# A change to a kernel

A Trainium2 kernel in raw Bass. Each change is traced through the code before it is run; then its result is given, and at the end why.

## The kernel

This version passes the check below. Parts that the changes do not touch are left out, as marked.

~~~python
import concourse.bass as bass
from concourse import mybir
from contextlib import ExitStack
F32 = mybir.dt.float32
F16 = mybir.dt.float16
BF16 = mybir.dt.bfloat16
I32 = mybir.dt.int32
U32 = mybir.dt.uint32
ALU = mybir.AluOpType
ACT = mybir.ActivationFunctionType
X_AXIS = mybir.AxisListType.X
P = 128
EPS = 1e-5
def gated_cross_attention_then_routed_ffn(nc, x, ctx_in, ind, g_attn, g_ffn, wq, wk, wv, wo,
                                          wr, br, w1, b1, w2, b2, out):
    B, NQ, D = x.shape
    KEYS = ctx_in.shape[1]
    HD = 64
    H = wq.shape[1] // HD
    NE, _, F = w1.shape
    DK = D // P
    FC = F // P
    PAIRS = H // 2
    HK = H * KEYS
    KC = -(-HK // P)
    HKP = KC * P
    T = B * NQ // P
    assert B == 2 and D == 256 and T == 16 and F == 1024 and NE == 8
    HPB = 512 // KEYS
    BANKS = [(h0, min(HPB, H - h0)) for h0 in range(0, H, HPB)]
    NB = len(BANKS)
    PPB = HPB // 2
    SC_A = 64.0
    SC_P = 1024.0
    SC_VW = 16.0
    SC_W1 = 64.0
    SC_W2 = 256.0
    NTOK = B * NQ
    CAP = NTOK + P
    NT = (NTOK + NE * (P - 1)) // P
    ROWS = 4
    RW = D + 4
    PAD_ID = 4095.0
    rowbuf = nc.dram_tensor("rowbuf", (NE * CAP + P, RW), F32, kind="Internal").ap()
    PK = 2 * KEYS
    spans = [[(a, c * P - a * PK) for a in range(PAIRS) if -P < c * P - a * PK < PK] for c in range(KC)]
    OFF = -min(o for chunk in spans for _, o in chunk)
    WID = OFF + P + max(o for chunk in spans for _, o in chunk)
    outf = out.rearrange("b n d -> (b n) d")
    FLAG = 5
    ctx = ExitStack()
    with ctx:
        def sb(name, shape, dt):
            return ctx.enter_context(nc.sbuf_tensor(name, shape, dt))
        def sem(name):
            return ctx.enter_context(nc.semaphore(name))
        WE = 2 * F
        WALL = sb("WALL", [P, NE, 4, WE], F16)
        wflat = WALL[:, :, :, :].rearrange("p e q n -> p (e q n)")
        EXP = 4 * WE
        def early(expert, n, off=0):
            a = expert * EXP + 2 * off
            return wflat[:, a:a + 2 * n].bitcast(F32)
        NBD = PAIRS * B * 2 * KEYS
# ... lines 65 to 71 left out
        wk_s = early(4, DK * H * HD).rearrange("p (k n) -> p k n", k=DK)
# ... lines 73 to 102 left out
        rstd1 = sb("rstd1", [P, T], F32)
        nhalf = sb("nhalf", [P, T], F32)
        bst1 = sb("bst1", [P, T, 6], F32)
        bst = sb("bst", [P, 6], F32)
# ... lines 107 to 125 left out
        jrow = sb("jrow", [P, NT, NE], F32)
        ecap = sb("ecap", [P, NE], F32)
        tA = sb("tA", [P, NT * NE], F32)
        tB = sb("tB", [P, NT * NE], F32)
        nt_e = sb("nt_e", [P, NE], F32)
        cum_e = sb("cum_e", [P, NE], F32)
        ej = sb("ej", [P, NT], F32)
        sj = sb("sj", [P, NT], F32)
        kj = sb("kj", [P, NT], F32)
        vj = sb("vj", [P, NT], F32)
        etab = sb("etab", [P, NT], I32)
        rtab = sb("rtab", [P, NT], I32)
        ptab = sb("ptab", [P, NE], I32)
        ppos = sb("ppos", [P, NE], I32)
        lane = sb("lane", [P, 1], F32)
        GROUP = 4
        DIGITS = GROUP + 2
        QP = -(-(NT + FLAG) // GROUP)
        assert NE ** DIGITS < 2 ** 24
        epad = sb("epad", [P, GROUP * QP + DIGITS], F32)
        qacc = sb("qacc", [P, 2, QP], F32)
        qtab = sb("qtab", [P, QP], I32)
        sc1 = ctx.enter_context(nc.sbuf_tensor("padrow", [P, RW], F32))
        inner = ExitStack()
        def sbi(name, shape, dt):
            return inner.enter_context(nc.sbuf_tensor(name, shape, dt))
        xth = sbi("xth", [P, DK, T * P], F16)
# ... lines 153 to 171 left out
        yb = sbi("yb", [P, D], F32)
        yt = sbi("yt", [P, D], F32)
        yo = sbi("yo", [P, 2, D], F32)
        inner.close()
        ps = [ctx.enter_context(nc.psum_tensor(f"ps{i}", [P, 512], F32)) for i in range(8)]
        S = ps[0:NB]
        PT = ps[3:6]
        O = ps[6]
        R = ps[7]
        RT, RS, RP = R[:, 0:D], R[:, D:D + NE], O[:, D:D + NE]
        CPB = 4
        PTB = [(c0, min(CPB, KC - c0)) for c0 in range(0, KC, CPB)]
        ld_ctx, ld_wk, ld_wv, ld_wq, ld_wo = (sem(n) for n in ("ld_ctx", "ld_wk", "ld_wv", "ld_wq", "ld_wo"))
        ld_x = [sem("ld_x0"), sem("ld_x1")]
        ld_small = sem("ld_small")
        ld_b1 = sem("ld_b1")
        consts = sem("consts")
        passed = sem("passed")
        const_id = sem("const_id")
        bd_zero = sem("bd_zero")
        filled = sem("filled")
        act_out = sem("act_out")
        dve_out = sem("dve_out")
        gate_ok = sem("gate_ok")
        vsc_ok = sem("vsc_ok")
# ... lines 197 to 237 left out
        s_ct = sem("s_ct")
        row_free = [sem(f"row_free{r}") for r in range(ROWS)]
        ld_xr = [sem("ld_xr0"), sem("ld_xr1")]
        w_in = [sem("w_in0"), sem("w_in1")]
        w_hi = sem("w_hi")
        w_lo = sem("w_lo")
        pad0 = sem("pad0")
        padded = sem("padded")
        pool_padded = sem("pool_padded")
        ld_b2 = sem("ld_b2")
        tab = sem("tab")
        tabs_ok = sem("tabs_ok")
        n_ok = sem("n_ok")
        ld_ra = [sem("ld_ra0"), sem("ld_ra1")]
        ld_rb = [sem("ld_rb0"), sem("ld_rb1")]
        f_xn = sem("f_xn")
        f_xt = sem("f_xt")
        f_xh = sem("f_xh")
        f_xl = sem("f_xl")
        f_h = sem("f_h")
        f_ge = sem("f_ge")
        f_hh = sem("f_hh")
        f_hl = sem("f_hl")
        f_y = sem("f_y")
        f_t1 = sem("f_t1")
# ... lines 263 to 267 left out
        NCONSTS = 13
        def wait(eng, s, v):
            if not isinstance(v, int) or v > 0:
                eng.wait_ge(s, v)
        def wait_apart(eng, s, v):
            wait(eng, s, v)
            eng.sem_inc(passed, 1)
        LAG = 4
        PEEL = 8
        def steps(eng, body):
            for s in range(PEEL):
                body(s, s % ROWS)
            with eng.Fori(PEEL // ROWS, T // ROWS) as q:
                for r in range(ROWS):
                    body(ROWS * q + r, r)
            for s in range(T, T + LAG):
                body(s, s % ROWS)
        VWF = KC // 2
        VW_STEPS = {0: range(0, 3), 1: range(3, VWF)}
        def vw_parts(s):
            return [(B - 1, i, i, ps[6 + i % 2]) for i in VW_STEPS.get(s, ())] if isinstance(s, int) else []
        def vw_at(i, b):
            return [v[:, b, 2 * i:2 * i + 2, :].rearrange("p c d -> p (c d)") for v in (vwh, vwl)]
        def has(s, lag):
            return not isinstance(s, int) or 0 <= s - lag < T
        FPEEL = 12
        def fsteps(eng, body):
            for s in range(FPEEL):
                body(s, s % GROUP)
            with eng.Fori(FPEEL // GROUP, NT // GROUP) as q:
                for r in range(GROUP):
                    body(GROUP * q + r, r)
            for s in range(NT - NT % GROUP, NT + FLAG):
                body(s, s % GROUP)
        PAD_SPLIT = (3, 6)
        FIRST = 4
        def fhas(s, lag):
            return not isinstance(s, int) or 0 <= s - lag < NT
        NP = 2 * NE
        AT_STEP = {1: 0, 2: 1, 3: 2, 4: 3, 16: 4, 17: 5, 18: 6, 19: 7}
        BETWEEN = range(len(AT_STEP), len(AT_STEP) + 0)
        AT_FSTEP = {p - BETWEEN.stop + 3: p for p in range(BETWEEN.stop, NP)}
        assert max(AT_FSTEP) < FPEEL
        def load_piece(p):
            if p >= 2:
                nc.sync.wait_ge(w_hi, p - 1)
                nc.sync.wait_ge(w_lo, p - 1)
            if p % 2 == 0:
                src, dst = w1[p // 2].rearrange("(k p) n -> p k n", p=P), stage[:, 0, :].rearrange(
                    "p (k n) -> p k n", k=DK)
            else:
                src, dst = w2[p // 2].rearrange("(c p) d -> p c d", p=P), stage[:, 1, :].rearrange(
                    "p (c d) -> p c d", c=FC)
            nc.sync.dma_start(dst, src).then_inc(w_in[p % 2], 16)
        def halves(p):
            place = WALL[:, p // 2, 2 * (p % 2):2 * (p % 2) + 2, :].rearrange("p q n -> p (q n)")
            if p % 2 == 0:
                return place[:, 0:WE], place[:, WE:2 * WE], stage[:, 0, :]
            place = place.rearrange("p (c q d) -> p c q d", q=2, d=D)
            return place[:, :, 0, :], place[:, :, 1, :], stage[:, 1, :].rearrange("p (c d) -> p c d", d=D)
        def high_of_piece(p):
            nc.scalar.wait_ge(w_in[p % 2], 16 * (p // 2 + 1))
            hi, _, src = halves(p)
            nc.scalar.activation(hi, src, ACT.Copy, scale=(SC_W1, SC_W2)[p % 2]).then_inc(w_hi, 1)
        def low_of_piece(p):
            nc.vector.wait_ge(w_hi, p + 1)
            hi, lo, src = halves(p)
            nc.vector.scalar_tensor_tensor(lo, src, (SC_W1, SC_W2)[p % 2], hi, ALU.mult, ALU.subtract)\
                .then_inc(w_lo, 1)
        fills = [("ctxT", 0, "D")]
        fills += [("k", g, "D") for g in range(NB)]
        fills += [("wqT", g, "AD"[g % 2]) for g in range(4)]
        fills += [("b1", 0, "D")]
        fills += [("a", (b, k, g), "D") for b in range(B) for k in range(DK) for g in range(NB)]
        fills += [("v", g, "D") for g in range(NB)]
        fills += [("x", g, "D") for g in range(T // 2)]
        fills += [("vw", (b, i), "D") for b in range(B - 1) for i in range(KC // 2)]
        released = []
        n_rel = {"A": 0, "D": 0}
        for kind, _, who in fills:
            n_rel[who] += 1
            released.append((who, n_rel[who]))
        hi_done = sem("hi_done")
        his = {}
        for n, (kind, _, _) in enumerate(fills):
            if kind in ("a", "x", "vw"):
                his[n] = len(his) + 1
        of_kind = {}
        for n, (kind, arg, _) in enumerate(fills):
            of_kind.setdefault(kind, []).append(n)
        LN1_AT = (of_kind["a"][5], of_kind["a"][11])
        def emptied(eng, n):
            who, v = released[n]
            eng.wait_ge(act_out if who == "A" else dve_out, v)
        def all_emptied(eng, kind):
            for who in "AD":
                v = max([released[n][1] for n in of_kind[kind] if released[n][0] == who], default=0)
                if v:
                    eng.wait_ge(act_out if who == "A" else dve_out, v)
        @block.sync
        def _(sp):
            sp.dma_start(ctx_s[:, :, :], ctx_in.rearrange("b k d -> k b d")).then_inc(ld_ctx, 16)
            sp.dma_start(wk_s, wk.rearrange("(k p) n -> p k n", p=P)).then_inc(ld_wk, 16)
            xv = x.rearrange("b (n p) d -> p n b d", p=P)
            xa = xall.rearrange("p (n b) d -> p n b d", b=B)
            sp.dma_start(wq_s, wq.rearrange("(k p) n -> p k n", p=P)).then_inc(ld_wq, 16)
            for i in range(2):
                for b in range(B):
                    sp.dma_start(xa[:, i * T // 4:(i + 1) * T // 4, b, :],
                                 xv[:, i * T // 4:(i + 1) * T // 4, b, :]).then_inc(ld_x[i], 16)
            sp.dma_start(wv_s, wv.rearrange("(k p) n -> p k n", p=P)).then_inc(ld_wv, 16)
            sp.dma_start(wo_s, wo.rearrange("(a p) d -> p a d", p=P)).then_inc(ld_wo, 16)
            sp.wait_ge(filled, len(fills))
            for p in range(BETWEEN.start):
                load_piece(p)
            sp.wait_ge(pad0, 1)
            sp.dma_start(rowbuf[NE * CAP:NE * CAP + P, :], sc1[:, :]).then_inc(padded, 16)
            sp.wait_ge(tabs_ok, 1)
            with sp.Fori(0, PAD_SPLIT[0]) as e:
                r = sp.value_load(ptab[0:1, bass.ds(e, 1)], min_val=0, max_val=NE * CAP)
                sp.dma_start(rowbuf[bass.ds(r, P), :], sc1[:, :]).then_inc(padded, 16)
            for p in BETWEEN:
                load_piece(p)
            sp.wait_ge(padded, 16 * (PAD_SPLIT[1] + 1))
            sp.wait_ge(pool_padded, 16 * (NE - PAD_SPLIT[1]))
            for i in range(ROWS):
                sp.wait_ge(row_free[i], 16 * (T // ROWS))
            def load_rows(t, buf, sems):
                r = sp.value_load(rtab[0:1, bass.ds(t, 1)], min_val=0, max_val=NE * CAP)
                sp.dma_start(buf, rowbuf[bass.ds(r, P), :]).then_inc(sems, 16)
            for t in range(FIRST):
                wait(sp, f_xn, t - 1)
                load_rows(t, ra[:, t % 2, :], ld_ra[t % 2])
            sp.wait_ge(s_pv, T)
            sp.dma_start(b2t[:, :, :].rearrange("p e d -> p (e d)"),
                         b2.rearrange("e d -> (e d)").unsqueeze(0).to_broadcast([P, NE * D])).then_inc(ld_b2, 16)
            for p in range(BETWEEN.stop, BETWEEN.stop + 2):
                load_piece(p)
            def fbody(s, quad):
                par = quad % 2
                if not isinstance(s, int) or FIRST <= s + 1 < NT:
                    wait(sp, f_xn, s)
                    load_rows(s + 1, ra[:, 1 - par, :], ld_ra[1 - par])
                if fhas(s, 4):
                    t = s - 4
                    wait(sp, f_yo, t - 1)
                    wait(sp, f_id, t - 1)
                    load_rows(t, rb[:, par, :], ld_rb[par])
                if isinstance(s, int) and s in AT_FSTEP and AT_FSTEP[s] + 2 < NP:
                    load_piece(AT_FSTEP[s] + 2)
            fsteps(sp, fbody)
        @block.gpsimd
        def _(pool):
# ... lines 421 to 431 left out
            pool.memset(seen[:, :], 0.0).then_inc(consts, 1)
            pool.memset(nhalf[:, :], -0.5).then_inc(consts, 1)
            pool.memset(epad[:, :], 0.0).then_inc(consts, 1)
            iota = lambda dst, pattern, base, cm: pool.iota(
# ... lines 436 to 439 left out
            iota(jrow[:, :, :], [[1, NT], [0, NE]], 0, 0)
            iota(ecap[:, :], [[CAP, NE]], 0, 0)
            iota(lane[:, :], [[0, 1]], 0, 1)
            for r in range(ROWS):
                pool.iota(row[:, r, D + 2:D + 3], [[0, 1]], base=(r % B) * NQ + (r // B - ROWS // B) * P,
# ... lines 445 to 452 left out
            pool.wait_ge(ln1_ve, 1)
            pool.tensor_tensor(rstd1[:, 0:T // 2], rstd1[:, 0:T // 2], nhalf[:, 0:T // 2], ALU.pow)\
                .then_inc(ln1_rs, 1)
            pool.wait_ge(ln1_ve, 2)
            pool.tensor_tensor(rstd1[:, T // 2:T], rstd1[:, T // 2:T], nhalf[:, T // 2:T], ALU.pow)\
                .then_inc(ln1_rs, 1)
            def body(s, quad):
                par = quad % 2
                if has(s, 3):
                    pool.wait_ge(s_ve, s - 3 + 1)
                    pool.tensor_tensor(row[:, (quad + 1) % ROWS, D:D + 1], ve2[:, :], nhalf[:, 0:1], ALU.pow).then_inc(s_rs, 1)
                if has(s, 0):
                    pool.wait_ge(s_rz, s + 1)
                    pv = probs[:, par, 0:HK].rearrange("p (h k) -> p h k", h=H)
                    pool.tensor_tensor(pv, pv, rz[:, par, :].unsqueeze(2).to_broadcast([P, H, KEYS]),
                                       ALU.mult).then_inc(s_nm, 1)
                if has(s, 4):
                    wait_apart(pool, s_po, s - 4 + 1)
                    pool.indirect_dma_start(rowbuf[:, :], bass.IndirectOffsetOnAxis(pos[:, quad, :], 0),
                                            row[:, quad, :], None).then_inc(row_free[quad], 16)
            steps(pool, body)
            pool.wait_ge(tabs_ok, 1)
            for e in range(PAD_SPLIT[1], NE):
                pool.indirect_dma_start(rowbuf[:, :], bass.IndirectOffsetOnAxis(ppos[:, e:e + 1], 0),
                                        sc1[:, :], None).then_inc(pool_padded, 16)
            def fbody(s, quad):
                par = quad % 2
                if fhas(s, 2):
                    t = s - 2
                    pool.wait_ge(f_hh, t + 1)
                    wait(pool, f_y, t - 1)
                    pool.tensor_tensor(hl[:, par, :, :], hid[:, par, :, :], hh[:, par, :, :],
                                       ALU.subtract).then_inc(f_hl, 1)
                if fhas(s, 5):
                    pool.wait_ge(f_id, s - 5 + 1)
                    pool.wait_ge(f_yo, s - 5 + 1)
                    pool.sem_inc(passed, 1)
                    pool.indirect_dma_start(outf[:, :], bass.IndirectOffsetOnAxis(ids[:, 1 - par, :], 0),
                                            yo[:, 1 - par, :], None, bounds_check=NTOK - 1,
                                            oob_is_err=False).then_inc(f_sc[1 - par], 16)
# ... lines 493 to 496 left out
        def _(act):
# ... lines 498 to 505 left out
            act.activation(gates[:, 2:4], gates[:, 0:2], ACT.Tanh).then_inc(gate_ok, 1)
            for n, (kind, arg, who) in enumerate(fills):
                bank = ps[n % 8]
                if kind == "k" or kind == "v":
                    pass
                elif kind == "wqT" and who == "A":
                    act.wait_ge(filled, n + 1)
                    act.activation(wqT[:, 2 * arg:2 * arg + 2, :].rearrange("p a d -> p (a d)"),
                                   bank[:, :], ACT.Copy).then_inc(act_out, 1)
                elif kind == "a":
                    b, k, g = arg
                    h0, nh = BANKS[g]
                    act.wait_ge(filled, n + 1)
                    act.activation(ah[:, b, k, h0 * KEYS:(h0 + nh) * KEYS], bank[:, 0:nh * KEYS],
                                   ACT.Copy, scale=SC_A / HD ** 0.5).then_inc(hi_done, 1)
                elif kind == "x":
                    act.wait_ge(filled, n + 1)
                    act.activation(xth[:, :, 2 * arg * P:(2 * arg + 2) * P],
                                   bank[:, :].rearrange("p (k m) -> p k m", k=DK), ACT.Copy).then_inc(hi_done, 1)
                elif kind == "vw":
                    b, i = arg
                    act.wait_ge(filled, n + 1)
                    act.activation(vwh[:, b, 2 * i:2 * i + 2, :].rearrange("p c d -> p (c d)"), bank[:, :],
                                   ACT.Copy).then_inc(hi_done, 1)
                for half, at in enumerate(LN1_AT):
                    if n == at:
                        act.wait_ge(ln1_nr, half + 1)
# ... lines 533 to 535 left out
            def body(s, quad):
                par = quad % 2
                if has(s, 0):
                    wait(act, s_pt, NB * (s - 1))
                    wait(act, s_rz, s - 1)
                    for g, (h0, nh) in enumerate(BANKS):
                        act.wait_ge(s_nb, NB * s + g + 1)
                        for h in range(h0, h0 + nh):
# ... lines 544 to 547 left out
                        ins.then_inc(s_ex, 1)
                        for b, i, n, bank in vw_parts(s)[g:(g + 1 if g < NB - 1 else VWF)]:
                            act.wait_ge(vw_full, n + 1)
                            act.activation(vw_at(i, b)[0], bank[:, :], ACT.Copy).then_inc(vw_hi, 1)
                if has(s, 2):
                    t = s - 2
                    wait(act, s_x2, t - 1)
                    bt = par
                    if isinstance(s, int):
                        src = x[bt, (t // 2) * P:(t // 2 + 1) * P, :]
                    else:
                        src = x[bt, bass.ds((t - bt) * (P // 2), P), :]
                    act.dma_start(xr[:, par, :], src).then_inc(ld_xr[par], 16)
                if has(s, 1):
                    t = s - 1
                    wait(act, s_pv, t - 1)
                    for g, (c0, n) in enumerate(PTB):
                        act.wait_ge(s_pt, NB * t + g + 1)
                        act.activation(pth[:, 1 - par, c0:c0 + n, :].rearrange("p c m -> p (c m)"),
                                       PT[g][:, 0:n * P], ACT.Copy, scale=SC_P).then_inc(s_ph, 1)
                if isinstance(s, int) and s in AT_STEP and s < T:
                    high_of_piece(AT_STEP[s])
                if has(s, 3):
                    act.wait_ge(s_t2, s - 3 + 1)
                    wait(act, s_ro, s - 3)
                    act.activation(xt2[:, :, :].rearrange("p k m -> p (k m)"), RT, ACT.Copy).then_inc(s_tc, 1)
                if isinstance(s, int) and s in AT_STEP and s >= T:
                    if s == T:
                        act.wait_ge(s_sc, NB * T)
                        act.wait_ge(s_pt, NB * T)
                    high_of_piece(AT_STEP[s])
            steps(act, body)
            act.wait_ge(pad0, 1)
            act.wait_ge(tabs_ok, 1)
            with act.Fori(*PAD_SPLIT) as e:
                r = act.value_load(ptab[0:1, bass.ds(e, 1)], min_val=0, max_val=NE * CAP)
                act.dma_start(rowbuf[bass.ds(r, P), :], sc1[:, :]).then_inc(padded, 16)
            for p in BETWEEN:
                high_of_piece(p)
            def fbody(s, quad):
                par = quad % 2
                if fhas(s, 1):
                    t = s - 1
                    act.wait_ge(f_xt, t + 1)
                    wait(act, f_h, 2 * (t - 1))
                    act.activation(fxh[:, 1 - par, :, :].rearrange("p k m -> p (k m)"), ps[1 - par][:, 0:D],
                                   ACT.Copy).then_inc(f_xh, 1)
                if fhas(s, 2):
                    t = s - 2
                    e = act.value_load(etab[0:1, bass.ds(t, 1)], min_val=0, max_val=NE - 1)
                    wait(act, f_hl, t - 1)
                    for g in range(2):
                        act.wait_ge(f_h, 2 * t + g + 1)
                        for c in range(FC // 2):
                            cc = g * FC // 2 + c
                            ins = act.activation(hid[:, par, cc, :], ps[2 + 2 * par + g][:, c * P:(c + 1) * P],
                                                 ACT.Gelu, bias=b1c[:, bass.ds(e * FC + cc, 1)],
                                                 scale=1.0 / SC_W1)
                        ins.then_inc(f_ge, 1)
                if isinstance(s, int) and s in AT_FSTEP:
                    high_of_piece(AT_FSTEP[s])
            fsteps(act, fbody)
        @block.tensor
        def _(pe):
            pe.wait_ge(consts, NCONSTS)
            for n, (kind, arg, who) in enumerate(fills):
                bank = ps[n % 8]
                if n >= 8:
                    emptied(pe, n - 8)
                if kind == "ctxT":
                    pe.wait_ge(ld_ctx, 16)
                    for k in range(DK):
                        for b in range(B):
                            c = (k * B + b) * KEYS
                            ins = pe.transpose(bank[:, c:c + KEYS], ctx_s[:, b, k * P:(k + 1) * P],
                                               ident[0:KEYS, 0:KEYS])
                elif kind in "kv":
                    if arg == 0:
                        emptied(pe, of_kind["ctxT"][0])
                        pe.wait_ge(ld_wk if kind == "k" else ld_wv, 16)
                    w = wk_s if kind == "k" else wv_s
                    pairs = range(arg * PPB, min((arg + 1) * PPB, PAIRS))
                    for i, a in enumerate(pairs):
                        for k in range(DK):
                            ins = pe.matmul(bank[:, i * B * KEYS:(i + 1) * B * KEYS],
                                            w[:, k, a * P:(a + 1) * P], ctxT[:, k, :],
                                            start=(k == 0), stop=(k == DK - 1))
                elif kind == "wqT":
                    if arg == 0:
                        pe.wait_ge(ld_wq, 16)
                    for i in range(2):
                        for k in range(DK):
                            a = 2 * arg + i
                            ins = pe.transpose(bank[:, (i * DK + k) * P:(i * DK + k + 1) * P],
                                               wq_s[:, k, a * P:(a + 1) * P], ident[:, :])
                elif kind == "b1":
                    pe.wait_ge(ld_b1, 16)
                    ins = pe.transpose(bank[:, 0:NE * FC], b1r[:, :], ident[0:NE * FC, 0:NE * FC])
                elif kind == "a":
                    b, k, g = arg
                    if n == of_kind["a"][0]:
                        all_emptied(pe, "wqT")
                        all_emptied(pe, "k")
                    for i, a in enumerate(range(g * PPB, min((g + 1) * PPB, PAIRS))):
                        ins = pe.matmul(bank[:, i * 2 * KEYS:(i + 1) * 2 * KEYS], wqT[:, a, k * P:(k + 1) * P],
                                        kbd[:, a, b, :, :].rearrange("p j k -> p (j k)"), start=True, stop=True)
                elif kind == "x":
                    pe.wait_ge(ln1_xn, 2 * arg + 2)
                    for k in range(DK):
                        for i in range(2):
                            ins = pe.transpose(bank[:, (k * 2 + i) * P:(k * 2 + i + 1) * P],
                                               xn[:, 2 * arg + i, k * P:(k + 1) * P], ident[:, :])
                elif kind == "vw":
                    b, a = arg
                    if n == of_kind["vw"][0]:
                        all_emptied(pe, "v")
                        pe.wait_ge(ld_wo, 16)
                    for j in range(2):
                        chunk = spans[2 * a + j]
                        for i, (pair, o) in enumerate(chunk):
                            ins = pe.matmul(bank[:, j * D:(j + 1) * D], vb[b][:, pair, OFF + o:OFF + o + P],
                                            wo_s[:, pair, :], start=(i == 0), stop=(i == len(chunk) - 1))
# ... lines 670 to 672 left out
            def router(s):
                if has(s, 4):
                    t = s - 4
                    pe.wait_ge(s_tc, t + 1)
                    for k in range(DK):
                        ins = pe.matmul(RS, xt2[:, k, :], wr_s[:, k, :], start=(k == 0), stop=(k == DK - 1))
                    ins.then_inc(s_ro, 1)
            def body(s, quad):
# ... lines 681 to 726 left out
                if has(s, 4):
                    t = s - 4
                    pe.wait_ge(s_oh, t + 1)
                    pe.matmul(RP, upper[:, :], onehot[:, :], start=True, stop=False)
                    pe.matmul(RP, ones[:, :], seen[:, :], start=False, stop=True).then_inc(s_px, 1)
                if has(s, 3):
                    t = s - 3
# ... lines 734 to 738 left out
            pe.wait_ge(s_ct, T)
            pe.matmul(RP, ones[:, :], seen[:, :], start=True, stop=True).then_inc(n_ok, 1)
            pe.wait_ge(tabs_ok, 1)
            packed = [None]
            def part_of(e, at, n):
                return wflat[:, at:at + (NE - 1) * EXP + n][:, bass.ds(e * EXP, n)]
            def fbody(s, quad):
                par = quad % 2
                if quad == 0:
                    group = s // GROUP
                    packed[0] = pe.value_load(qtab[0:1, bass.ds(group, 1)], min_val=0,
                                              max_val=NE ** DIGITS - 1)
                def e_of(digit):
                    return packed[0] // NE ** digit % NE
                if fhas(s, 1):
                    t = s - 1
                    pe.wait_ge(f_xn, t + 1)
                    wait(pe, f_xl, t - 1)
                    for k in range(DK):
                        ins = pe.transpose(ps[1 - par][:, k * P:(k + 1) * P], xnf[:, 1 - par, k * P:(k + 1) * P],
                                           ident[:, :])
                    ins.then_inc(f_xt, 1)
                if fhas(s, 4):
                    t = s - 4
                    e_out = e_of(quad)
                    if isinstance(s, int) and s < FPEEL:
                        pe.wait_ge(w_lo, 2 * e_out + 2)
                    pe.wait_ge(f_hl, t + 1)
                    wait(pe, f_yo, t - 1)
                if fhas(s, 2):
                    t = s - 2
                    e_in = e_of(2 + quad)
                    if isinstance(s, int) and s < FPEEL:
                        pe.wait_ge(w_lo, 2 * e_in + 1)
                    pe.wait_ge(f_xl, t + 1)
                    wait(pe, f_ge, 2 * (t - 1))
                for c in range(FC):
                    if fhas(s, 2):
                        hb = ps[2 + 2 * par + c // (FC // 2)]
                        dst = hb[:, (c % (FC // 2)) * P:(c % (FC // 2) + 1) * P]
                        for k in range(DK):
                            for i, (q, r) in enumerate(((0, fxh), (0, fxl), (1, fxh))):
                                ins = pe.matmul(dst, part_of(e_in, q * WE + k * F + c * P, P),
                                                r[:, par, k, :],
                                                start=(k == 0 and i == 0), stop=(k == DK - 1 and i == 2))
                        if c % (FC // 2) == FC // 2 - 1:
                            ins.then_inc(f_h, 1)
                    if fhas(s, 4):
                        at = 2 * WE + c * 2 * D
                        wide = (ps[6 + par][:, :], hh[:, par, c, :], 2 * D)
                        narrow = (ps[6 + par][:, 0:D], hl[:, par, c, :], D)
                        for i, (dst, l, n) in enumerate((wide, narrow) if c < FC - 1 else (narrow, wide)):
                            ins = pe.matmul(dst, l, part_of(e_out, at, n), start=(c == 0 and i == 0),
                                            stop=(c == FC - 1 and i == 1))
                        if c == FC - 1:
                            ins.then_inc(f_y, 1)
                if isinstance(s, int) and s == FPEEL - 1:
                    pe.wait_ge(w_lo, NP)
            fsteps(pe, fbody)
        @block.vector
        def _(dve):
# ... lines 800 to 853 left out
            def statistics(half):
                h = slice(half * T // 2, (half + 1) * T // 2)
                dve.wait_ge(ld_x[half], 32)
                for t in range(h.start, h.stop):
                    dve.bn_stats(bst1[:, t, :], xall[:, t, :]).then_inc(ln1_st, 1)
                for t in range(h.start, h.stop):
                    dve.wait_ge(ln1_st, t + 1)
                    dve.bn_aggr(mv[:, t, :], bst1[:, t, :]).then_inc(ln1_mv, 1)
                dve.wait_ge(ln1_mv, h.stop)
                dve.tensor_scalar(rstd1[:, h], mv[:, h, 1], EPS, None, ALU.add).then_inc(ln1_ve, 1)
            def shift(half):
                h = slice(half * T // 2, (half + 1) * T // 2)
                dve.wait_ge(ln1_rs, half + 1)
                dve.scalar_tensor_tensor(nmr1[:, h], mv[:, h, 0], -1.0, rstd1[:, h], ALU.mult, ALU.mult)\
                    .then_inc(ln1_nr, 1)
            statistics(0)
            dve.wait_ge(gate_ok, 1)
            dve.tensor_scalar(vsc[:, :, :].rearrange("p b k -> p (b k)"), ind_b[:, :], gates[:, 2:3], SC_VW,
                              ALU.mult, ALU.mult).then_inc(vsc_ok, 1)
            for i, n in enumerate(of_kind["a"]):
                if i == 2:
# ... lines 875 to 885 left out
            def body(s, quad):
                par = quad % 2
                t3, t4, other, r3 = s - 3, s - 4, 1 - par, (quad + 1) % ROWS
                def largest(g):
                    h0, nh = BANKS[g]
                    dve.wait_ge(s_sc, NB * s + g + 1)
                    dve.tensor_reduce(mx[:, h0:h0 + nh],
                                      S[g][:, 0:nh * KEYS].rearrange("p (h k) -> p h k", k=KEYS),
                                      X_AXIS, ALU.max).then_inc(s_mx, 1)
                def negated(g):
                    h0, nh = BANKS[g]
                    dve.wait_ge(s_mx, NB * s + g + 1)
                    dve.tensor_scalar(nb[:, h0:h0 + nh], mx[:, h0:h0 + nh], -1.0 / SC_A, None, ALU.mult)\
                        .then_inc(s_nb, 1)
# ... lines 900 to 906 left out
                if has(s, 3):
# ... lines 908 to 910 left out
                    dve.scalar_tensor_tensor(row[:, r3, 0:D], O[:, 0:D], 1.0 / (SC_P * SC_VW), xr[:, other, :],
                                             ALU.mult, ALU.add).then_inc(s_x2, 1)
                if has(s, 0):
                    largest(NB - 1)
                if has(s, 4):
                    dve.wait_ge(s_ro, t4 + 1)
                    dve.tensor_tensor(sc8[:, :], RS, br_b[:, :], ALU.add).then_inc(s_sb, 1)
                if has(s, 0):
                    negated(NB - 1)
# ... lines 920 to 925 left out
                if has(s, 3):
                    dve.tensor_scalar(row[:, r3, D + 2:D + 3], row[:, r3, D + 2:D + 3], float(ROWS // B * P), None,
                                      ALU.add).then_inc(ids_ok, 1)
                if has(s, 4):
                    dve.wait_ge(s_ix, t4 + 1)
# ... lines 931 to 940 left out
                    dve.bn_aggr(mv2[:, :], bst[:, :]).then_inc(s_ag, 1)
                if has(s, 3):
                    dve.wait_ge(s_ag, t3 + 1)
                    dve.tensor_scalar(ve2[:, :], mv2[:, 1:2], EPS, None, ALU.add).then_inc(s_ve, 1)
                if has(s, 3):
                    dve.wait_ge(s_rs, t3 + 1)
                    dve.scalar_tensor_tensor(row[:, r3, D + 1:D + 2], mv2[:, 0:1], -1.0, row[:, r3, D:D + 1],
                                             ALU.mult, ALU.mult).then_inc(s_nr, 1)
                    wait(dve, s_t2, t3)
                    dve.wait_ge(s_nr, t3 + 1)
                    dve.tensor_scalar(xn2[:, :], row[:, r3, 0:D], row[:, r3, D:D + 1], row[:, r3, D + 1:D + 2],
                                      ALU.mult, ALU.add).then_inc(s_xn, 1)
                if isinstance(s, int) and s - 1 in AT_STEP and s < T:
                    low_of_piece(AT_STEP[s - 1])
                for b, i, n, bank in vw_parts(s):
                    dve.wait_ge(vw_hi, n + 1)
                    hi, lo = vw_at(i, b)
                    dve.tensor_tensor(lo, bank[:, :], hi, ALU.subtract).then_inc(vw_lo, 1)
                if has(s, 0):
                    dve.wait_ge(s_ex, NB * (s + 1))
                    dve.reciprocal(rz[:, par, :], z[:, par, :]).then_inc(s_rz, 1)
                if has(s, 4):
                    dve.wait_ge(s_px, t4 + 1)
                    dve.tensor_tensor_reduce(junk8[:, :], onehot[:, :], RP, 1.0, 0.0, ALU.mult, ALU.add,
                                             rank[:, :]).then_inc(s_rk, 1)
                    dve.tensor_tensor(seen[:, :], seen[:, :], onehot[:, :], ALU.add).then_inc(s_ct, 1)
                    dve.wait_ge(s_rk, t4 + 1)
                    dve.scalar_tensor_tensor(pos[:, quad, :], idxf[:, :], float(CAP), rank[:, :],
                                             ALU.mult, ALU.add).then_inc(s_po, 1)
                if has(s, 1):
                    t = s - 1
                    for g, (c0, n) in enumerate(PTB):
                        dve.wait_ge(s_ph, NB * t + g + 1)
                        dve.scalar_tensor_tensor(ptl[:, other, c0:c0 + n, :].rearrange("p c m -> p (c m)"),
                                                 PT[g][:, 0:n * P], SC_P,
                                                 pth[:, other, c0:c0 + n, :].rearrange("p c m -> p (c m)"),
                                                 ALU.mult, ALU.subtract).then_inc(s_pl, 1)
                if isinstance(s, int) and s - 1 in AT_STEP and T < s < T + LAG - 1:
                    low_of_piece(AT_STEP[s - 1])
            steps(dve, body)
            tabn = [0]
            def link(ins):
                tabn[0] += 1
                ins.then_inc(tab, 1)
                dve.wait_ge(tab, tabn[0])
            dve.wait_ge(n_ok, 1)
            v = lambda t, a, b: t[:, 0:a * b].rearrange("p (a b) -> p a b", a=a)
            link(dve.tensor_tensor(v(tA, NE, T), RP.unsqueeze(2).to_broadcast([P, NE, T]), k128[:, :, :],
                                   ALU.is_gt))
            dve.tensor_tensor(ptab[:, :], RP, ecap[:, :], ALU.add)
            dve.scalar_tensor_tensor(ppos[:, :], RP, lane[:, 0:1], ecap[:, :], ALU.add, ALU.add)
            link(dve.tensor_reduce(nt_e[:, :], v(tA, NE, T), X_AXIS, ALU.add))
            link(dve.tensor_tensor(v(tA, NE, NE), nt_e[:, :].unsqueeze(1).to_broadcast([P, NE, NE]),
                                   incl[:, :, :], ALU.mult))
            link(dve.tensor_reduce(cum_e[:, :], v(tA, NE, NE), X_AXIS, ALU.add))
            link(dve.tensor_tensor(v(tA, NT, NE), cum_e[:, :].unsqueeze(1).to_broadcast([P, NT, NE]),
                                   jrow[:, :, :], ALU.is_le))
            dve.tensor_reduce(ej[:, :], v(tA, NT, NE), X_AXIS, ALU.add)
            link(dve.tensor_tensor(v(tB, NT, NE), v(tA, NT, NE),
                                   nt_e[:, :].unsqueeze(1).to_broadcast([P, NT, NE]), ALU.mult))
            link(dve.tensor_reduce(sj[:, :], v(tB, NT, NE), X_AXIS, ALU.add))
            dve.tensor_scalar(vj[:, :], ej[:, :], float(NE), float(P), ALU.is_lt, ALU.mult)
            dve.tensor_scalar(epad[:, 4:4 + NT], ej[:, :], float(NE - 1), None, ALU.min)
            link(dve.tensor_tensor(kj[:, :], jrow[:, :, 0], sj[:, :], ALU.subtract))
            link(dve.tensor_tensor(kj[:, :], kj[:, :], vj[:, :], ALU.mult))
            dve.tensor_scalar(etab[:, :], ej[:, :], float(NE - 1), None, ALU.min)
            digit = lambda d: epad[:, d:d + GROUP * QP].rearrange("p (q g) -> p q g", g=GROUP)[:, :, 0]
            acc = digit(DIGITS - 1)
            for d in range(DIGITS - 2, -1, -1):
                to = qacc[:, d % 2, :] if d else qtab[:, :]
                link(dve.scalar_tensor_tensor(to, acc, float(NE), digit(d), ALU.mult, ALU.add))
                acc = to
            link(dve.scalar_tensor_tensor(rtab[:, :], ej[:, :], float(CAP), kj[:, :], ALU.mult, ALU.add))
            dve.memset(junk8[:, 0:1], 0.0).then_inc(tabs_ok, 1)
            for p in (AT_STEP[T + LAG - 2], AT_STEP[T + LAG - 1], *BETWEEN):
                low_of_piece(p)
            def fbody(s, quad):
                par = quad % 2
                if fhas(s, 0):
                    wait(dve, f_xt, s - 1)
                    dve.wait_ge(ld_ra[par], (s - par) * 8 + 16)
                    dve.tensor_scalar(xnf[:, par, :], ra[:, par, 0:D], ra[:, par, D:D + 1], ra[:, par, D + 1:D + 2],
                                      ALU.mult, ALU.add).then_inc(f_xn, 1)
                if fhas(s, 5):
                    t, other = s - 5, 1 - par
                    e = dve.value_load(etab[0:1, bass.ds(t, 1)], min_val=0, max_val=NE - 1)
                    dve.wait_ge(f_y, t + 1)
                    if isinstance(s, int) and t == 0:
                        dve.wait_ge(ld_b2, 16)
                    wait(dve, f_yo, t)
                    dve.scalar_tensor_tensor(yb[:, :], ps[6 + other][:, D:2 * D], 1.0 / SC_W2,
                                             b2t[:, :, :].rearrange("p e d -> p (e d)")[:, bass.ds(e * D, D)],
                                             ALU.mult, ALU.add).then_inc(f_t1, 1)
                    dve.wait_ge(ld_rb[other], (t - other) * 8 + 16)
                    wait(dve, f_sc[other], (t - other) * 8)
                    dve.tensor_copy(ids[:, other, :], rb[:, other, D + 2:D + 3]).then_inc(f_id, 1)
                    dve.wait_ge(f_t1, t + 1)
                    dve.scalar_tensor_tensor(yt[:, :], ps[6 + other][:, 0:D], 1.0 / SC_W2, yb[:, :],
                                             ALU.mult, ALU.add).then_inc(f_t2, 1)
                    dve.wait_ge(f_t2, t + 1)
                    dve.scalar_tensor_tensor(yo[:, other, :], yt[:, :], gates[:, 3:4], rb[:, other, 0:D],
                                             ALU.mult, ALU.add).then_inc(f_yo, 1)
                if fhas(s, 1):
                    t = s - 1
                    dve.wait_ge(f_xh, t + 1)
                    dve.tensor_tensor(fxl[:, 1 - par, :, :].rearrange("p k m -> p (k m)"), ps[1 - par][:, 0:D],
                                      fxh[:, 1 - par, :, :].rearrange("p k m -> p (k m)"),
                                      ALU.subtract).then_inc(f_xl, 1)
                if fhas(s, 2):
                    t = s - 2
                    dve.wait_ge(f_ge, 2 * (t + 1))
                    wait(dve, f_y, t - 1)
                    dve.tensor_copy(hh[:, par, :, :], hid[:, par, :, :]).then_inc(f_hh, 1)
                if isinstance(s, int) and s in AT_FSTEP:
                    low_of_piece(AT_FSTEP[s])
            fsteps(dve, fbody)
_INS = ['x', 'ctx_1024', 'fside_BxS2_0', 'g_xattn', 'g_ffn', 'L0_xattn_Wq', 'L0_xattn_Wk', 'L0_xattn_Wv',
        'L0_xattn_Wo', 'L0_ffn_wr', 'L0_ffn_br', 'L0_ffn_w1', 'L0_ffn_b1', 'L0_ffn_w2', 'L0_ffn_b2']
_OUTS = [((2, 1024, 256), 'float32')]
def kernel(**inputs):
# ... lines 1061 to 1066 left out
    for name in _INS:
        a = _np.ascontiguousarray(inputs[name])
        arrays[f"in_{name}_dram"] = a
        args.append(nc.dram_tensor(f"in_{name}_dram", a.shape, _mybir.dt.from_np(a.dtype), kind="ExternalInput").ap())
    for i, (shape, dtype) in enumerate(_OUTS):
        dt = _mybir.dt.from_np(_np.dtype(dtype))
        args.append(nc.dram_tensor(f"out_{i}_dram", shape, dt, kind="ExternalOutput").ap())
# ... lines 1074 to 1078 left out
~~~

## The check

Each version is built for the chip and then run in the instruction-level simulator with its race detector on. The run must end, and the outputs must be finite and agree with the reference within bounds. A version can fail by a data race, a semaphore race, a deadlock, NaN or inf, wrong values, a read of memory that it has not written, or a refusal by the build. The simulator fills memory that was never written with NaN and refuses most reads of bytes that still belong to an earlier tile.

## Change 1, to the kernel above

~~~diff
--- before.py
+++ after.py
@@ -137,6 +137,7 @@
         rtab = sb("rtab", [P, NT], I32)
         ptab = sb("ptab", [P, NE], I32)
         ppos = sb("ppos", [P, NE], I32)
+        gelu_at = sb("gelu_at", [P, 1], F32)
         lane = sb("lane", [P, 1], F32)
         GROUP = 4
         DIGITS = GROUP + 2
@@ -247,6 +248,7 @@
         ld_b2 = sem("ld_b2")
         tab = sem("tab")
         tabs_ok = sem("tabs_ok")
+        pads_ok = sem("pads_ok")
         n_ok = sem("n_ok")
         ld_ra = [sem("ld_ra0"), sem("ld_ra1")]
         ld_rb = [sem("ld_rb0"), sem("ld_rb1")]
@@ -304,7 +306,8 @@
         def fhas(s, lag):
             return not isinstance(s, int) or 0 <= s - lag < NT
         NP = 2 * NE
-        AT_STEP = {1: 0, 2: 1, 3: 2, 4: 3, 16: 4, 17: 5, 18: 6, 19: 7}
+        AT_STEP = {1: 0, 2: 1, 3: 2, 5: 3, 16: 4, 17: 5, 18: 6, 19: 7}
+        LOW_AT = {2: (0, 0, 1), 3: (1, 0, 1), 4: (2, 0, 2), 5: (2, 1, 2), 6: (3, 0, 2), 7: (3, 1, 2)}
         BETWEEN = range(len(AT_STEP), len(AT_STEP) + 0)
         AT_FSTEP = {p - BETWEEN.stop + 3: p for p in range(BETWEEN.stop, NP)}
         assert max(AT_FSTEP) < FPEEL
@@ -329,11 +332,14 @@
             nc.scalar.wait_ge(w_in[p % 2], 16 * (p // 2 + 1))
             hi, _, src = halves(p)
             nc.scalar.activation(hi, src, ACT.Copy, scale=(SC_W1, SC_W2)[p % 2]).then_inc(w_hi, 1)
-        def low_of_piece(p):
+        def low_of_piece(p, part=0, parts=1):
             nc.vector.wait_ge(w_hi, p + 1)
             hi, lo, src = halves(p)
-            nc.vector.scalar_tensor_tensor(lo, src, (SC_W1, SC_W2)[p % 2], hi, ALU.mult, ALU.subtract)\
-                .then_inc(w_lo, 1)
+            n = src.shape[1] // parts
+            hi, lo, src = (v[:, part * n:(part + 1) * n] for v in (hi, lo, src))
+            ins = nc.vector.scalar_tensor_tensor(lo, src, (SC_W1, SC_W2)[p % 2], hi, ALU.mult, ALU.subtract)
+            if part == parts - 1:
+                ins.then_inc(w_lo, 1)
         fills = [("ctxT", 0, "D")]
         fills += [("k", g, "D") for g in range(NB)]
         fills += [("wqT", g, "AD"[g % 2]) for g in range(4)]
@@ -367,7 +373,8 @@
         @block.sync
         def _(sp):
             sp.dma_start(ctx_s[:, :, :], ctx_in.rearrange("b k d -> k b d")).then_inc(ld_ctx, 16)
-            sp.dma_start(wk_s, wk.rearrange("(k p) n -> p k n", p=P)).then_inc(ld_wk, 16)
+            for g in (slice(0, PPB * P), slice(PPB * P, H * HD)):
+                sp.dma_start(wk_s[:, :, g], wk.rearrange("(k p) n -> p k n", p=P)[:, :, g]).then_inc(ld_wk, 16)
             xv = x.rearrange("b (n p) d -> p n b d", p=P)
             xa = xall.rearrange("p (n b) d -> p n b d", b=B)
             sp.dma_start(wq_s, wq.rearrange("(k p) n -> p k n", p=P)).then_inc(ld_wq, 16)
@@ -382,13 +389,14 @@
                 load_piece(p)
             sp.wait_ge(pad0, 1)
             sp.dma_start(rowbuf[NE * CAP:NE * CAP + P, :], sc1[:, :]).then_inc(padded, 16)
-            sp.wait_ge(tabs_ok, 1)
+            sp.wait_ge(pads_ok, 1)
             with sp.Fori(0, PAD_SPLIT[0]) as e:
                 r = sp.value_load(ptab[0:1, bass.ds(e, 1)], min_val=0, max_val=NE * CAP)
                 sp.dma_start(rowbuf[bass.ds(r, P), :], sc1[:, :]).then_inc(padded, 16)
             for p in BETWEEN:
                 load_piece(p)
             sp.wait_ge(padded, 16 * (PAD_SPLIT[1] + 1))
+            sp.wait_ge(tabs_ok, 1)
             sp.wait_ge(pool_padded, 16 * (NE - PAD_SPLIT[1]))
             for i in range(ROWS):
                 sp.wait_ge(row_free[i], 16 * (T // ROWS))
@@ -471,7 +479,7 @@
                     pool.indirect_dma_start(rowbuf[:, :], bass.IndirectOffsetOnAxis(pos[:, quad, :], 0),
                                             row[:, quad, :], None).then_inc(row_free[quad], 16)
             steps(pool, body)
-            pool.wait_ge(tabs_ok, 1)
+            pool.wait_ge(pads_ok, 2)
             for e in range(PAD_SPLIT[1], NE):
                 pool.indirect_dma_start(rowbuf[:, :], bass.IndirectOffsetOnAxis(ppos[:, e:e + 1], 0),
                                         sc1[:, :], None).then_inc(pool_padded, 16)
@@ -578,10 +586,12 @@
                     high_of_piece(AT_STEP[s])
             steps(act, body)
             act.wait_ge(pad0, 1)
-            act.wait_ge(tabs_ok, 1)
+            act.wait_ge(pads_ok, 1)
             with act.Fori(*PAD_SPLIT) as e:
                 r = act.value_load(ptab[0:1, bass.ds(e, 1)], min_val=0, max_val=NE * CAP)
                 act.dma_start(rowbuf[bass.ds(r, P), :], sc1[:, :]).then_inc(padded, 16)
+            act.activation(gelu_at[:, :], nhalf[:, 0:1], ACT.Gelu)
+            act.wait_ge(tabs_ok, 1)
             for p in BETWEEN:
                 high_of_piece(p)
             def fbody(s, quad):
@@ -625,6 +635,8 @@
                     if arg == 0:
                         emptied(pe, of_kind["ctxT"][0])
                         pe.wait_ge(ld_wk if kind == "k" else ld_wv, 16)
+                    elif kind == "k":
+                        pe.wait_ge(ld_wk, 32)
                     w = wk_s if kind == "k" else wv_s
                     pairs = range(arg * PPB, min((arg + 1) * PPB, PAIRS))
                     for i, a in enumerate(pairs):
@@ -950,8 +962,8 @@
                     dve.wait_ge(s_nr, t3 + 1)
                     dve.tensor_scalar(xn2[:, :], row[:, r3, 0:D], row[:, r3, D:D + 1], row[:, r3, D + 1:D + 2],
                                       ALU.mult, ALU.add).then_inc(s_xn, 1)
-                if isinstance(s, int) and s - 1 in AT_STEP and s < T:
-                    low_of_piece(AT_STEP[s - 1])
+                if isinstance(s, int) and s in LOW_AT:
+                    low_of_piece(*LOW_AT[s])
                 for b, i, n, bank in vw_parts(s):
                     dve.wait_ge(vw_hi, n + 1)
                     hi, lo = vw_at(i, b)
@@ -985,10 +997,11 @@
                 dve.wait_ge(tab, tabn[0])
             dve.wait_ge(n_ok, 1)
             v = lambda t, a, b: t[:, 0:a * b].rearrange("p (a b) -> p a b", a=a)
+            dve.tensor_tensor(ptab[:, :], RP, ecap[:, :], ALU.add).then_inc(pads_ok, 1)
+            dve.scalar_tensor_tensor(ppos[:, :], RP, lane[:, 0:1], ecap[:, :], ALU.add, ALU.add)\
+                .then_inc(pads_ok, 1)
             link(dve.tensor_tensor(v(tA, NE, T), RP.unsqueeze(2).to_broadcast([P, NE, T]), k128[:, :, :],
                                    ALU.is_gt))
-            dve.tensor_tensor(ptab[:, :], RP, ecap[:, :], ALU.add)
-            dve.scalar_tensor_tensor(ppos[:, :], RP, lane[:, 0:1], ecap[:, :], ALU.add, ALU.add)
             link(dve.tensor_reduce(nt_e[:, :], v(tA, NE, T), X_AXIS, ALU.add))
             link(dve.tensor_tensor(v(tA, NE, NE), nt_e[:, :].unsqueeze(1).to_broadcast([P, NE, NE]),
                                    incl[:, :, :], ALU.mult))
~~~

### Trace

1. The hunks in order.
 - New SBUF tensor `gelu_at` [P,1] F32.
 - New semaphore `pads_ok`.
 - `AT_STEP` moves piece 3 from step 4 to step 5; new `LOW_AT` schedules the low halves of pieces 0..3 on steps 2..7.
 - `low_of_piece` takes `part, parts` and slices `hi, lo, src` on dim 1; only the last part increments `w_lo`.
 - The `wk_s` load becomes two DMAs on `ld_wk`, split at column `PPB * P`.
 - SP waits `pads_ok` 1 before its pad loop, with `tabs_ok` later.
 - Pool waits `pads_ok` 2 instead of `tabs_ok`.
 - ACT waits `pads_ok` 1, runs its pad loop, issues a Gelu into `gelu_at`, then waits `tabs_ok`.
 - PE adds `ld_wk` 32 for k groups above 0.
 - DVE uses `LOW_AT` below T.
 - DVE computes `ptab` and `ppos` first, each incrementing `pads_ok`.

2. `gelu_at` is written once by ACT and read by nobody. Its input `nhalf` is a Pool memset incrementing `consts`. Does anything order it? PE starts with `pe.wait_ge(consts, NCONSTS)`; its work leads to `n_ok`, DVE waits on that before `pads_ok`, and ACT waits for `pads_ok`. The memset is ordered by that chain. Four bytes per partition is small growth.

3. Low parts, shapes. For even p, `place[:, 0:WE]` has 2048 columns and `stage[:, 0, :]` viewed by `src` has DK*F = 2048; two parts give n = 1024. For odd p the views are [P, 8, 256] (FC = 8), so n = 4 and dim 1 is sliced 0:4 and 4:8. With `parts=1`, n is the whole dim. Every element is covered once.

4. Low parts, order. Piece 2: part 0 at DVE step 4, part 1 at step 5, and `w_lo` becomes 3 only after part 1. Could part 0 still be writing when PE reads? The Trainium skill's VectorE page says that the queue is strict FIFO with a pipeline drain between ops, and that a same-engine read-after-write is the unsafe case; here no later DVE op reads part 0's output. The increment of the later part follows the earlier one on the same queue, with whole instructions in between or a wait on `w_hi`. This gives no suspicion that survives.

5. Does the new schedule cycle? SP `load_piece(2)` needs `w_hi` 1 and `w_lo` 1: ACT step 1 and DVE step 2. `load_piece(3)` needs 2 and 2: ACT step 2, DVE step 3. ACT step 3 then does high 2 (`w_hi` 3), and DVE steps 4 and 5 wait for `w_hi` 3. ACT step 5 does high 3, and DVE steps 6 and 7 wait for `w_hi` 4. `load_piece(4)` needs `w_hi` 3 and `w_lo` 3, so it cannot overwrite stage slot 0 before part 1 of piece 2. `load_piece(5)` needs 4 and 4, reached at DVE step 7. ACT takes pieces 4..7 at steps 16..19, DVE takes 4 and 5 at steps 17 and 18, and the last two after `steps`. All `LOW_AT` keys are below PEEL = 8, so they are Python ints. The counts match.

6. `pads_ok`. Both increments come from DVE in queue order: `ptab` first, `ppos` second. SP and ACT read only `ptab` and wait for 1; Pool reads `ppos` and waits for 2. Could a wait for 1 be met by `ppos`? Not before `ptab`, since VectorE is a strict FIFO queue. The RP reads follow `dve.wait_ge(n_ok, 1)`. `ecap` and `lane` come from Pool, and the same PE `consts` chain orders them as far as printed.

7. Moved `tabs_ok` waits. SP waits for it before `load_rows` reads `rtab`; ACT waits before `fbody` reads `etab`. Pool reads no table in `fbody`, and its `f_hh` wait comes from DVE work after the tables. Pad rows start at count + e*CAP, so they do not meet the scattered rows. The order against the scatters was never carried by `tabs_ok` beyond `n_ok`, which still precedes `pads_ok`.

8. The `wk` split, sizes. `wqT` has 4 groups of two pairs, so PAIRS = 8 and H*HD = 1024. `of_kind["a"][11]` must exist with B*DK = 4, and S occupies banks below 3, so NB = 3. Three groups over 16 heads give HPB = 6 (the pair grouping needs PPB = 3). The slices are columns 0:384 and 384:1024. Group 0 reads pairs 0..2, columns 0:384; groups 1 and 2 read the second DMA's columns.

9. Does group 0's wait prove the first slice has landed? SP issues
 `sp.dma_start(wk_s[:, :, g], ...).then_inc(ld_wk, 16)`
 twice with no wait in between. PE for arg 0 executes `pe.wait_ge(ld_wk if kind == "k" else ld_wv, 16)`, then matmuls `w[:, k, a * P:(a + 1) * P]`. Each DMA spans 128 partitions and runs on up to 16 SDMA engines, each adding 1 when its share lands. Example: the first DMA has 12 engine shares landed and the second 4, because four engines went on to the second transfer early. The semaphore then reads 16 while four engines' partitions of columns 0:384 are still stale.

10. Could same-queue order close it? The Trainium skill's DMA page states that completion is not FIFO per issuing engine, and that two in-flight DMAs sharing a semaphore can pass the first threshold before the first has landed, with stale partitions seen on trn2. PE's only other waits there are `ld_ctx` (through ctxT) and `emptied`; neither tells of `wk`. Nothing printed closes it.

11. Contrast: `ld_x[i]` also takes two DMAs, but its reader waits 32, the full total. `padded` is awaited at 16 * 7, also its total. The `ld_wk` 32 wait for groups 1 and 2 is likewise sound. Only the intermediate value 16 can be met by different sets of increments.

12. Weighing. The sole fault is the wait on `ld_wk` at 16, with two unordered DMAs incrementing the same semaphore. It comes early, at the second fill. The same hole lets PE read `wk_s` bytes that a DMA may still be writing, so a data-race report is the neighbouring form; the root is the wait that either DMA's increments can satisfy. A run in which the first DMA happens to finish first would still give right values, so wrong values are less likely than a report by the race detector. The forecast is a semaphore race.

Verdict before the run: it fails with a semaphore race (chance of passing: 17 in 100).

### Result

The version failed with a semaphore race.

~~~text
SemaphoreRace: PE (I-3190) waits for semaphore $101 ld_wk >= 16, which can be met by SP (I-53) (incremented it to 16) and also by SP (I-54) (incremented it to 32): on hardware the wait may pass after either.
~~~

## Trying a fix

Step 9 found it. PE's wait `ld_wk >= 16` can be met by shares of SP I-53 (to 16) and I-54 (to 32). Group 0 needs proof of its own slice, without waiting for both; a second semaphore for columns 384:1024 keeps the early start.

~~~diff
--- before.py
+++ after.py
@@ -184,4 +184,5 @@
         PTB = [(c0, min(CPB, KC - c0)) for c0 in range(0, KC, CPB)]
         ld_ctx, ld_wk, ld_wv, ld_wq, ld_wo = (sem(n) for n in ("ld_ctx", "ld_wk", "ld_wv", "ld_wq", "ld_wo"))
+        ld_wk_rest = sem("ld_wk_rest")
         ld_x = [sem("ld_x0"), sem("ld_x1")]
         ld_small = sem("ld_small")
@@ -374,6 +375,6 @@
         def _(sp):
             sp.dma_start(ctx_s[:, :, :], ctx_in.rearrange("b k d -> k b d")).then_inc(ld_ctx, 16)
-            for g in (slice(0, PPB * P), slice(PPB * P, H * HD)):
-                sp.dma_start(wk_s[:, :, g], wk.rearrange("(k p) n -> p k n", p=P)[:, :, g]).then_inc(ld_wk, 16)
+            for g, landed in ((slice(0, PPB * P), ld_wk), (slice(PPB * P, H * HD), ld_wk_rest)):
+                sp.dma_start(wk_s[:, :, g], wk.rearrange("(k p) n -> p k n", p=P)[:, :, g]).then_inc(landed, 16)
             xv = x.rearrange("b (n p) d -> p n b d", p=P)
             xa = xall.rearrange("p (n b) d -> p n b d", b=B)
@@ -637,5 +638,5 @@
                         pe.wait_ge(ld_wk if kind == "k" else ld_wv, 16)
                     elif kind == "k":
-                        pe.wait_ge(ld_wk, 32)
+                        pe.wait_ge(ld_wk_rest, 16)
                     w = wk_s if kind == "k" else wv_s
                     pairs = range(arg * PPB, min((arg + 1) * PPB, PAIRS))
~~~

Each semaphore now takes one DMA and is awaited at its full 16, so group 0 knows that columns 0:384 landed and groups 1 and 2 wait for the rest. The new semaphore takes one more slot, far from a likely limit. A left-out line that waits on `ld_wk` at 32 would hang, and the first fault may have hidden another in the `pads_ok` or `LOW_AT` hunks. Steps 5 to 7 make both unlikely. Chance of passing: 88 in 100.

The patched version passed the check.

The run confirms that one semaphore per DMA ends the semaphore race; the patched version was not run on a chip. It cures the fault and gives up one more semaphore, with no overlap or part of the change lost. In the forecast, "Steps 5 to 7 make both unlikely" is too wide: those steps speak of `LOW_AT` and `pads_ok`, while a left-out wait on `ld_wk` was excluded only by the run. No run tested the other hunks alone.

## Why change 1 failed

The rule that decides: an increment that a wait did not count is safe when it is ordered after that wait, or after the increments that the wait counted. The second DMA's increments were ordered after neither, because SP issued both DMAs with no wait in between, and engine shares finish independently, as the Trainium skill's DMA page explains. Before the change, one DMA was the semaphore's only printed incrementer. A run on a chip could go wrong too: the same page reports stale partitions on trn2 from this pattern. This kernel on a chip: not run.

The trace in hindsight. The forecast was right. Step 9 decided it, step 10 closed the escape through queue order, and step 11 rightly cleared the waits for the full totals.

Step 4 is false in its source: "VectorE page says that the queue is strict FIFO". That page gives the drain; strict FIFO stands on the TensorE and PSUM pages. The conclusion is unaffected. Step 10's "only other waits" leaves out PE's earlier `pe.wait_ge(consts, NCONSTS)`; the message shows that this wait does not close the gap either.

Steps 2 and 6 rest partly on left-out lines, since most `consts` increments behind `NCONSTS` are not printed. In step 8, HPB = 6 is inferred; KEYS is not printed.

The patched version keeps the low-half schedule, `pads_ok` and the early Gelu, so the questions raised in steps 2 to 7 are settled for the simulator only.

To carry over. When one load is split into several DMAs so that a reader can start on the first part, look for a wait at an intermediate value of a semaphore they share. Such a wait is sound only if the increments that it does not count are ordered after the wait, or after the increments that it counts. Otherwise wait for the full total, or give each DMA in flight its own semaphore.
